# A change to a kernel

A Trainium2 kernel in Tile. Each change is traced through the code before it is run; then its result is given, and at the end why.

## The inputs

The reference program's inputs, by name, type and shape:

~~~text
L0_attn_x: float32 [4, 512, 256]
L0_attn_Wq_down: float32 [256, 48]
L0_attn_q_norm_w: float32 [48]
L0_attn_Wq_up: float32 [48, 2048]
L0_attn_Wq_rope: float32 [256, 1024]
L0_attn_Wkv_down: float32 [256, 64]
L0_attn_kv_norm_w: float32 [64]
L0_attn_Wk_up: float32 [64, 2048]
L0_attn_Wv_up: float32 [64, 2048]
L0_attn_Wk_rope: float32 [256, 1024]
L0_attn_Wout: float32 [2048, 256]
L0_ffn_gate_w: float32 [16, 256]
L0_ffn_W1: float32 [16, 176, 256]
L0_ffn_W2: float32 [16, 256, 176]
L0_ffn_W3: float32 [16, 176, 256]
L0_ffn_Ws1: float32 [352, 256]
L0_ffn_Ws2: float32 [256, 352]
L0_ffn_Ws3: float32 [352, 256]
L0_c: float32 [4, 256]
L0_wmod: float32 [256, 1536]
~~~

## The kernel

This version passes the check below. Parts that the changes do not touch are left out, as marked.

~~~python
from collections import deque
from contextlib import ExitStack
import numpy as np
import concourse.bass as bass
import concourse.tile as tile
from concourse import mybir
from concourse.bass import ts
from concourse.masks import make_identity
from concourse._compat import with_exitstack
F32 = mybir.dt.float32
I32 = mybir.dt.int32
AF = mybir.ActivationFunctionType
ALU = mybir.AluOpType
AX = mybir.AxisListType
PSUM = bass.MemoryType.PSUM
DRAM = bass.MemoryType.DRAM
P = 128
B, S, D = 4, 512, 256
NT = S // P
KD = D // P
H, HD, RD = 16, 128, 64
NPAIR = H // 2
DQ, DKV = 48, 64
E, I = 16, 176
NG, TOPG, TOPK = 4, 2, 4
SH = 2 * I
NB = B * NT
T = B * S
# ... lines 29 to 40 stand in the diff
AHEAD = 3
MW = (3, 7)
THETA = 10000.0
SCALE = (HD + RD) ** -0.5
SWAP = [i ^ 1 for i in range(32)]
@with_exitstack
def adaln_block(ctx: ExitStack, tc: tile.TileContext, a: dict):
    nc = tc.nc
    const = ctx.enter_context(tc.tile_pool(name="const", bufs=1))
    ident = const.tile([P, P], F32, name="ident")
    make_identity(nc, ident)
# ... lines 52 to 63 stand in the diff
    nc.vector.memset(half, -0.5)
    dram = ctx.enter_context(tc.tile_pool(name="dram", bufs=1, space=DRAM))
    xs = dram.tile([XS, ROW], F32, name="xs")
    ys = dram.tile([T * TOPK, D], F32, name="ys")
    modd = dram.tile([B, 4, D], F32, name="modd")
    h2d = dram.tile([B, P, KD, S], F32, name="h2d")
    tabs = [dram.tile([n, 2], I32, name=f"tab{i}") for i, n in enumerate((EARLY, NTILE - EARLY))]
    used = dram.tile([1, E], I32, name="used")
    rdd = dram.tile([B * NPAIR, 2 * NT, P], F32, name="rdd")
    fill = const.tile([P, ROW], F32, name="fill")
    taken = const.tile([P, E], F32, name="taken")
    psum = ctx.enter_context(tc.tile_pool(name="psum", bufs=2, space=PSUM))
    one = ctx.enter_context(tc.tile_pool(name="one", bufs=1))
    mw0 = ctx.enter_context(tc.tile_pool(name="mw0", bufs=MW[0]))
    x_dram = a["x"].rearrange("b (t p) d -> p (b t) d", p=P)
    out_dram = a["out"].rearrange("b (t p) d -> p (b t) d", p=P)
    def rsqrt(out, var, n):
        nc.gpsimd.tensor_tensor(out, var, half[:, 0:n], ALU.pow)
    def norm(pool, b, name, tag, out):
        st = pool.tile([P, NT, 6], F32, tag="st", name=f"st_{name}")
        mv = pool.tile([P, NT, 2], F32, tag="mv", name=f"mv_{name}")
# ... lines 85 to 92 stand in the diff
        rsqrt(rs, ve, NT)
# ... lines 94 to 101 stand in the diff
            )
            if t % 2:
                yield
    routed = {}
    rows = {}
    def spread(b):
        rows[b] = one.tile([P, 3, D], F32, tag="rows", name=f"rows_{b}")
        nc.sync.dma_start(rows[b], modd[b : b + 1, 0:3, :].to_broadcast([P, 3, D]))
    def rank(name, s, n, out):
        r = one.tile([P, NT, n], F32, tag="rk", name=f"rk_{name}")
        out.append(r)
        for t in range(0, NT, 2):
            shape = [P, 2, n, n]
# ... lines 115 to 133 stand in the diff
        xn = xn[0]
        h2T = one.tile([P, KD, S], F32, tag="h2T", name=f"h2T_{b}")
        engine = nc.gpsimd if b < B - 1 else nc.vector
# ... lines 137 to 153 stand in the diff
                nc.tensor.matmul(
                    pg[:, t, :], h2T[:, k, ts(t, P)], gw[:, k, :],
                    start=(k == 0), stop=(k == KD - 1),
                )
        yield
        s = one.tile([P, NT, E], F32, tag="s", name=f"s_{b}")
# ... lines 160 to 170 stand in the diff
        yield from rank(f"g{b}", gs, NG, gm)
        gm = gm[0]
        nc.vector.tensor_scalar(gm, gm, float(TOPG), None, ALU.is_lt)
        ms = one.tile([P, NT, E], F32, tag="ms", name=f"ms_{b}")
        nc.vector.tensor_tensor(
            ms.rearrange("p t (g e) -> p t g e", g=NG),
            s.rearrange("p t (g e) -> p t g e", g=NG),
            gm.unsqueeze(3).to_broadcast([P, NT, NG, E // NG]), ALU.mult,
        )
        r = []
        yield from rank(f"e{b}", ms, E, r)
# ... lines 182 to 198 stand in the diff
            sv[:, :, 0, :], pp, first.unsqueeze(1).to_broadcast([P, NT, E]), ALU.add
        )
        nc.vector.tensor_tensor(sel, sel, s, ALU.mult)
        tot = one.tile([P, NT], F32, tag="tot", name=f"tot_{b}")
        nc.vector.tensor_reduce(tot, sel, AX.X, ALU.add)
        rt = one.tile([P, NT], F32, tag="rt", name=f"rt_{b}")
        nc.vector.reciprocal(rt, tot)
        nc.vector.tensor_tensor(
            sv[:, :, 1, :], sel, rt.unsqueeze(2).to_broadcast([P, NT, E]), ALU.mult
        )
        yield
        shape = [P, NT, TOPK, E]
        eq = one.tile(shape, F32, tag="eq", name=f"eqk_{b}")
        nc.vector.tensor_tensor(
# ... lines 213 to 251 stand in the diff
        n_tiles = NTILE - EARLY if late else EARLY
        pn = psum.tile([P, E], F32, tag="st", bufs=4, name=f"pn_{late}")
        nc.tensor.matmul(pn, ones, run, start=True, stop=True)
        yield
        def small(name, w, dt=F32):
            return one.tile([P, w], dt, tag=f"sch_{name}", name=f"{name}_{late}")
        v = nc.vector
        ni = small("ni", E, I32)
# ... lines 260 to 266 stand in the diff
        v.tensor_copy(n, ni)
        if late:
            v.tensor_tensor(n, n, taken, ALU.subtract)
        m = one.tile([P, E, E], F32, tag="gr", name=f"m_{late}")
        v.tensor_tensor(m, before, n.unsqueeze(1).to_broadcast([P, E, E]), ALU.mult)
        yield
        starts = small("starts", E)
        v.tensor_reduce(starts, m, AX.X, ALU.add)
        ends = small("ends", E)
        v.tensor_tensor(ends, starts, n, ALU.add)
        done = small("done", E + 1)
        v.memset(done[:, 0:1], 1.0)
        v.tensor_scalar(done[:, 1:], ends, number, None, ALU.is_le)
        er = small("er", 2)
        v.tensor_reduce(er[:, 0:1], done[:, 1:], AX.X, ALU.add)
        yield
        its = small("its", E)
        v.tensor_tensor(its, done[:, 0:E], done[:, 1:], ALU.subtract)
        if late:
            v.tensor_tensor(starts, starts, taken, ALU.subtract)
        else:
            v.tensor_scalar(taken, starts, -1.0, float(EARLY), ALU.mult, ALU.add)
            v.tensor_scalar(taken, taken, 0.0, None, ALU.max)
            v.tensor_tensor(taken, taken, n, ALU.min)
        v.tensor_tensor(its, its, starts, ALU.mult)
        past = small("past", 1)
        v.tensor_reduce(past, its, AX.X, ALU.add)
        yield
        v.tensor_tensor(past, number, past, ALU.subtract)
        v.tensor_scalar(past, past, float(P), None, ALU.mult)
        v.scalar_tensor_tensor(er[:, 1:2], er[:, 0:1], float(CAP), past, ALU.mult, ALU.add)
        v.tensor_scalar(er[:, 1:2], er[:, 1:2], float(E * CAP), None, ALU.min)
# ... lines 299 to 314 stand in the diff
            tc.add_to_no_dep_group("late", d.ins)
    order = ExitStack()
    order.enter_context(
        tc.manual_schedule(engines={getattr(mybir.EngineType, e) for e in ("PE", "DVE", "Activation", "SP")})
    )
    with ExitStack() as actx:
        aw = actx.enter_context(tc.tile_pool(name="aw", bufs=1))
        big = actx.enter_context(tc.tile_pool(name="big", bufs=2))
        tmp = actx.enter_context(tc.tile_pool(name="tmp", bufs=2))
        wdown = aw.tile([P, KD, DKV + DQ], F32, name="wdown")
# ... lines 325 to 328 left out
        cq = aw.tile([P, NT, P], F32, name="cq")
        wvo = aw.tile([P, NPAIR, D], F32, name="wvo")
        qn = aw.tile([DQ, 1], F32, name="qn")
        kvn = aw.tile([P, 1], F32, name="kvn")
        cT = aw.tile([P, KD, B], F32, name="cT")
        sc = aw.tile([P, KD, B], F32, name="sc")
        kb = [aw.tile([P, 2, S], F32, name=f"kb{i}") for i in range(2)]
        ckT = aw.tile([P, S], F32, name="ckT")
        wm = a["wmod"].rearrange("(k p) n -> p k n", p=P)
        room = tmp.tile([P, 4, KD, 2 * D], F32, tag="et", name="room", bufs=1)
        wmod = [room[:, i] for i in range(3)]
        wk = room[:, 3].rearrange("p k n -> p (k n)").rearrange("p (h r) -> p h r", r=DKV)
        wq = one.tile([P, H, DQ], F32, tag="h2T", name="wq")
        wv = [one.tile([P, H // 2, DKV], F32, tag="hr", name=f"wv{i}", bufs=2) for i in range(2)]
        wo = tmp.tile([P, H, D], F32, tag="a", name="wo")
        nc.sync.dma_start(cT, a["cT"].rearrange("(k p) b -> p k b", p=P))
        nc.sync.dma_start(x[:, 0:NT, :], x_dram[:, 0:NT, :])
        nc.sync.dma_start(wmod[0], wm[:, :, 0 : 2 * D])
        nc.sync.dma_start(wdown, a["wdown"].rearrange("(k p) n -> p k n", p=P))
        nc.sync.dma_start(kvn, a["kvn"])
# ... lines 349 to 357 left out
        nc.sync.dma_start(wo, a["wo"].rearrange("(h p) d -> p h d", p=P))
        nc.vector.memset(run, 0.0)
        nc.gpsimd.memset(wqk, 0.0)
        nc.gpsimd.memset(cq, 0.0)
        def rest():
            for i in range(2):
                nc.sync.dma_start(wmod[1 + i], wm[:, :, (2 + 2 * i) * D : (4 + 2 * i) * D])
# ... lines 365 to 371 stand in the diff
            pm = psum.tile([P, 4, B], F32, tag="st", bufs=4, name="pm")
            for m in range(4):
                for k in range(KD):
                    nc.tensor.matmul(
                        pm[:, m, :], wmod[0][:, k, ts(m, P)], sc[:, k, :],
                        start=(k == 0), stop=(k == KD - 1),
                    )
            nc.vector.tensor_copy(modT, pm)
            nc.vector.tensor_scalar(modT[:, 2:4, :], modT[:, 2:4, :], 1.0, None, ALU.add)
        def absorb():
            for g in range(2):
                pq = psum.tile([DQ, NPAIR, DKV], F32, tag="st", bufs=4, name=f"pwqk_{g}")
# ... lines 384 to 388 left out
                nc.vector.tensor_scalar(
                    wqk[0:DQ, ts(g, NPAIR // 2), :].rearrange("p j (i r) -> p (j i) r", i=2),
                    pq, qn, SCALE, ALU.mult, ALU.mult,
                )
        def gates():
            for g in range(NPAIR // 2):
                pv = psum.tile([P, 2, D], F32, tag="st", bufs=4, name=f"pwvo_{g}")
# ... lines 396 to 402 left out
                nc.vector.tensor_scalar(wvo[:, ts(g, 2), :], pv, kvn, None, ALU.mult)
            mod = one.tile([B, 4, D], F32, tag="h2T", name="mod")
            for i in range(2):
                pg = psum.tile([B, 2, D], F32, tag="st", bufs=4, name=f"pg_{i}")
# ... lines 407 to 413 left out
            nc.vector.tensor_scalar(mod[:, 2], mod[:, 2], 1.0, None, ALU.add)
            for i in (0, 3):
                yield
                g = mod[:, i]
                sign = tmp.tile([B, D], F32, tag="sign", name=f"sign_{i}", bufs=1)
                nc.vector.tensor_scalar(sign, g, 0.0, 2.0, ALU.is_ge, ALU.mult)
                nc.vector.tensor_scalar(sign, sign, -1.0, None, ALU.add)
                nc.vector.tensor_tensor(g, g, sign, ALU.mult)
                nc.vector.scalar_tensor_tensor(g, g, 0.25, sign, ALU.max, ALU.mult)
            nc.sync.dma_start(modd, mod)
            nc.sync.dma_start(fill, a["fill"])
            nc.sync.dma_start(xs[E * CAP : XS, :], fill)
        st = {}
        def down(b):
# ... lines 428 to 435 stand in the diff
                    nc.tensor.transpose(pt[:, ts(t, P)], xn[:, t, ts(k, P)], ident)
                yield
# ... lines 438 to 444 stand in the diff
                    nc.tensor.matmul(
                        pd[:, t, :], hT[:, k, ts(t, P)], wdown[:, k, :],
                        start=(k == 0), stop=(k == KD - 1),
                    )
            yield
# ... lines 450 to 482 stand in the diff
        def keys(i):
            for s in range(2):
                r = slice(s * 64, s * 64 + 64)
                nc.gpsimd.tensor_copy(kb[i][r, s, :], ckT[r, :])
        def turned(b, j, which):
            d = st[b]
            if which == "q":
                d["qb"][j] = big.tile([P, 2, S], F32, tag="qb", name=f"qb_{b}_{j}")
            w, dst = (wqr, d["qb"][j]) if which == "q" else (wkr, kb[j % 2])
            pp = psum.tile([P, S], F32, tag="proj", name=f"pp{which}_{b}_{j}")
            for k in range(KD):
                nc.tensor.matmul(
                    pp, w[:, k, ts(j, P)], d["hT"][:, k, :], start=(k == 0), stop=(k == KD - 1)
                )
            t0 = tmp.tile([P, S], F32, tag="t0", name=f"t0{which}_{b}_{j}", bufs=1)
            nc.scalar.copy(t0, pp)
            def after():
                t1 = tmp.tile([P, S], F32, tag="t1", name=f"t1{which}_{b}_{j}", bufs=1)
                nc.gpsimd.tensor_tensor(t1, t0, rope[:, 0, :], ALU.mult)
                t2 = tmp.tile([P, S], F32, tag="t2", name=f"t2{which}_{b}_{j}", bufs=1)
                nc.vector.tensor_tensor(t2, pp, rope[:, 1, :], ALU.mult)
                t3 = tmp.tile([P, S], F32, tag="t3", name=f"t3{which}_{b}_{j}")
                nc.vector.stream_shuffle(t3, t2, SWAP)
                nc.gpsimd.tensor_tensor(dst[64:128, 0, :], t1[64:128, :], t3[64:128, :], ALU.add)
                nc.gpsimd.tensor_tensor(dst[0:64, 1, :], t1[0:64, :], t3[0:64, :], ALU.add)
            return after
        def absorbed(b, j):
            d = st[b]
            qb = d["qb"][j]
            pa = psum.tile([P, S], F32, tag="proj", name=f"pa_{b}_{j}")
            nc.tensor.matmul(pa, wqk[:, j, :], d["cqT"], start=True, stop=True)
            nc.scalar.copy(qb[0:64, 0, :], pa[0:64, :])
            nc.scalar.copy(qb[64:128, 1, :], pa[64:128, :])
        def score(b, j, slot):
            s, t = divmod(slot, NT)
            pc = psum.tile([P, S], F32, tag="st", bufs=4, name=f"psc_{b}_{j}_{slot}")
            nc.tensor.matmul(
                pc, st[b]["qb"][j][:, s, ts(t, P)], kb[j % 2][:, s, :], start=True, stop=True
            )
            return pc
        def soft(g, slot, pc):
            nm = tmp.tile([P, 1], F32, tag="nm", name=f"nm_{g}_{slot}", bufs=4)
            nc.vector.tensor_reduce(nm, pc, AX.X, ALU.max, negate=True)
            if slot == 0:
                den[g] = tmp.tile([P, 2 * NT], F32, tag="den", name=f"den_{g}", bufs=2)
                at[g] = tmp.tile([P, NT, 2, NT, NT, 32], F32, tag="a", name=f"a_{g}")
            if g < LASTP:
                e = tmp.tile([P, S], F32, tag="e", name=f"e_{g}_{slot}", bufs=4)
            else:
                e = at[g].rearrange("p l s h t j -> p (l s h t j)")[:, ts(slot, S)]
            nc.scalar.activation(e, pc, AF.Exp, bias=nm, accum_out=den[g][:, slot : slot + 1])
            es[g, slot] = e
            def after():
                s, t = divmod(slot, NT)
                if g == LASTP:
                    rd = tmp.tile([P, 1], F32, tag="rd1", name=f"rd_{g}_{slot}", bufs=4)
                    nc.vector.reciprocal(rd, den[g][:, slot : slot + 1])
                    nc.vector.tensor_scalar(e, e, rd, None, ALU.mult)
                    return
                nc.vector.transpose(
                    at[g][:, :, s, :, t, :].rearrange("p l h j -> p h l j"),
                    e.rearrange("p (h l j) -> p h l j", l=NT, j=32),
                )
                if slot == 2 * NT - 1:
                    move(g)
            return after
        def move(g):
# ... lines 550 to 553 left out
            for q in range(NT):
                for l in range(NT):
                    nc.sync.dma_start(
                        et[g][ts(l, 32), q].rearrange("p s h n -> p (s h n)"),
                        at[g][ts(q, 32), l].rearrange("p s h t j -> p (s h t j)"),
                    )
        def everywhere(g):
            pr = psum.tile([2 * NT, P], F32, tag="st", bufs=4, name=f"prd_{g}")
            nc.tensor.transpose(pr, rds[g], ident)
            rdT = tmp.tile([2 * NT, P], F32, tag="rdT", name=f"rdT_{g}", bufs=1)
            rdb[g] = tmp.tile([P, S], F32, tag="rdb", name=f"rdb_{g}", bufs=1)
            def after():
                nc.scalar.copy(rdT, pr)
                nc.sync.dma_start(rdd[g], rdT)
                for s in range(2):
                    nc.sync.dma_start(
                        rdb[g][ts(s, 64), :],
                        rdd[g, ts(s, NT), :].rearrange("t p -> (t p)").unsqueeze(0).to_broadcast([64, S]),
                    )
            return after
        def flip(g, s, k, vector):
            pt = psum.tile([P, S], F32, tag="st", bufs=4, name=f"ptr_{g}_{s}_{k}")
# ... lines 576 to 583 left out
            else:
                nc.scalar.copy(out, pt)
        def values(g):
            b, j = pairs[g]
            d = st[b]
            cx = psum.tile([P, S], F32, tag="proj", name=f"cx_{g}")
            for k in range(NT):
                for s in range(2):
                    nc.tensor.matmul(
                        cx[s * 64 : s * 64 + 64, :].rearrange("p (q n) -> p q n", q=NT),
                        d["ckv"][:, k, 0, :], et[g][:, :, s, k, :],
                        start=(k == 0), stop=(k == NT - 1),
                    )
            def after():
# ... lines 598 to 602 left out
                else:
                    nc.vector.tensor_tensor(
                        out, v, rdb[g].rearrange("p (t q j) -> p q t j", q=NT, j=32), ALU.mult
                    )
            return after
        def project(g, t):
            b, j = pairs[g]
            d = st[b]
            if (j, t) == (0, 0):
                d["po"] = [
                    psum.tile([P, 2, D], F32, tag=f"po{t2}", bufs=1, name=f"po_{b}_{t2}")
# ... lines 614 to 623 left out
                start=False, stop=(j == NPAIR - 1 and t % 2 == 1),
            )
            if j == NPAIR - 1 and t % 2:
                o = one.tile([P, 2, D], F32, tag=("gr", "eq")[t2], name=f"o_{b}_{t2}")
                nc.vector.tensor_tensor(
                    o, d["po"][t2], rows[b][:, 0, :].unsqueeze(1).to_broadcast([P, 2, D]), ALU.mult
                )
# ... lines 631 to 657 stand in the diff
        turned_k = turned(0, 0, "k")
        for _ in first_down:
            pass
        turned_k()
        keys(0)
        absorbed(0, 0)
        rest()
        steps["route"].append(gates())
        pairs = [(b, j) for b in range(B) for j in range(NPAIR)]
        LASTP = len(pairs) - 1
        den, at, es, et, rds, rdb = {}, {}, {}, {}, {}, {}
        then_do = []
        ahead = None
        for g, (b, j) in enumerate(pairs):
            then = pairs[g + 1] if g < LASTP else None
            for slot in range(2 * NT):
                if (j, slot) == (2 if b == 0 else 0, 0) and b + 1 < B:
                    steps["down"].append(down(b + 1))
                if (j, slot) == (2, 1) and b:
                    steps["route"].append(route(b - 1))
                if (j, slot) == (6, 0):
                    spread(b)
                todo, then_do = then_do, []
                pc = ahead or score(b, j, slot)
                ahead = None
                turn = soft(g, slot, pc)
                for f in todo:
                    f()
                then_do.append(turn)
                if slot == 0 and g > 1:
# ... lines 688 to 695 stand in the diff
                        keys(0)
                if then is not None:
                    if slot == 1:
                        then_do.insert(0, turned(*then, "k"))
                    if slot == 2:
# ... lines 701 to 712 stand in the diff
            f()
        values(LASTP - 1)()
        step_all("route")
        for k in range(NT):
            for s in range(2):
                flip(LASTP, s, k, s == 1)
            project(LASTP - 1, k)
# ... lines 720 to 723 left out
    mt = ctx.enter_context(tc.tile_pool(name="mt", bufs=2))
    found = {}
    def look_up(i):
        late = int(i >= EARLY)
        at = i - EARLY * late
        n = min(AHEAD, (NTILE - EARLY if late else EARLY) - at)
        _, v = nc.values_load_multi_w_load_instructions(
            tabs[late][at : at + n, :].rearrange("i c -> (i c)").unsqueeze(0),
            engines=[mybir.EngineType.SP], min_val=0, max_val=E * CAP,
            skip_runtime_bounds_check_because="both are clamped where they are computed",
        )
        for k in range(n):
            e = nc.s_assert_within(
                v[2 * k], 0, E - 1, skip_runtime_bounds_check_because="clamped where it is computed"
            )
            found[i + k] = e, v[2 * k + 1]
    def load(i):
        late = int(i >= EARLY)
        if i not in found:
            look_up(i)
        e, r = found.pop(i)
        pool = mw0 if i % sum(MW) < MW[0] else mw
        we = pool.tile([P, KD * 2 * I], F32, tag="we", name=f"we_{i}")
        nc.sync.dma_start(we, a["we"][bass.ds(e, 1)].rearrange("o p n -> p (o n)"))
        wl = pool.tile([I2, 2 * D], F32, tag="wl", name=f"wl_{i}")
        nc.sync.dma_start(wl, a["wl"][bass.ds(e, 1)].rearrange("o p n -> p (o n)"))
        xt = pool.tile([P, ROW], F32, tag="xt", name=f"xt_{i}")
        d = nc.sync.dma_start(xt, xs[bass.ds(r, P), :])
        if not late:
            tc.declare_no_dep(d.ins, group="late", reason="the last batch's rows come behind these")
            tc.add_to_no_dep_group("early", d.ins)
        return xt, we, wl
    def turn(xt, i):
        px = psum.tile([P, KD, P], F32, tag="st", bufs=4, name=f"px_{i}")
# ... lines 758 to 762 left out
    def hidden(i, xT, we):
        ph = psum.tile([P, 2 * I], F32, tag="proj", name=f"ph_{i}")
# ... lines 765 to 771 left out
        nc.vector.tensor_tensor(g, g, ph[:, I:], ALU.mult)
        return g
    def back(i, g):
        pg = psum.tile([I2, 2, P], F32, tag="st", bufs=4, name=f"pgT_{i}")
# ... lines 776 to 778 left out
        nc.scalar.copy(gT, pg)
        return gT
    def output(i, gT, xt, we, wl):
        py = psum.tile([P, D], F32, tag=f"po{i % 2}", bufs=1, name=f"py_{i}")
        for f in range(2):
            nc.tensor.matmul(py, gT[:, f, :], wl[:, ts(f, D)], start=(f == 0), stop=(f == 1))
        y = mt.tile([P, D], F32, tag="y", name=f"y_{i}", bufs=12)
        nc.scalar.activation(y, py, AF.Copy, scale=xt[:, D : D + 1])
        s = nc.gpsimd.indirect_dma_start(
            out=ys[:, :],
            out_offset=bass.IndirectOffsetOnAxis(ap=xt[:, D + 1 : D + 2].bitcast(I32), axis=0),
            in_=y, in_offset=None, bounds_check=T * TOPK - 1, oob_is_err=False,
        )
        tc.declare_no_dep(s.ins, group="out", reason="each row is written once")
        tc.add_to_no_dep_group("out", s.ins)
    loaded, turned, g = {}, {}, {}
    ws13 = mt.tile([P, KD, 2 * SH], F32, name="ws13", bufs=1)
    ws2 = mt.tile([P, NFS, D], F32, name="ws2", bufs=1)
    gb = mt.tile([P, B, D], F32, name="gb", bufs=1)
    h2T = []
    late_rows = [mt.tile([P, TOPK, ROW], F32, tag=f"h{t}", name=f"hl_{t}", bufs=1) for t in range(NT)]
    last = route(B - 1)
    for i in range(-2, NTILE):
        if i + 2 < NTILE:
            loaded[i + 2] = load(i + 2)
            turned[i + 2] = turn(loaded[i + 2][0], i + 2)
        if i >= 0:
            gT = back(i, g.pop(i))
        if 0 <= i + 1 < NTILE:
            g[i + 1] = hidden(i + 1, turned.pop(i + 1), loaded[i + 1][1])
        if i >= 0:
# ... lines 810 to 816 stand in the diff
            nc.sync.dma_start(ws13, a["ws13"].rearrange("(k p) n -> p k n", p=P))
            nc.sync.dma_start(
                ws2[:, 0 : NFS - 1, :], a["ws2"][0 : (NFS - 1) * P, :].rearrange("(f p) d -> p f d", p=P)
            )
            nc.sync.dma_start(ws2[0:LASTS, NFS - 1, :], a["ws2"][(NFS - 1) * P : SH, :])
            nc.sync.dma_start(gb, modd[:, 3, :].unsqueeze(0).to_broadcast([P, B, D]))
            for b in range(B):
                h2T.append(mt.tile([P, KD, S], F32, tag=f"h{b}", name=f"h2_{b}", bufs=1))
                nc.sync.dma_start(h2T[b], h2d[b])
    order.close()
    def combine(t):
        yt = mt.tile([P, TOPK, D], F32, tag="yt", name=f"yt_{t}", bufs=4)
        nc.sync.dma_start(
            yt, ys[t * P * TOPK : (t + 1) * P * TOPK, :].rearrange("(p k) d -> p k d", k=TOPK)
        )
        nc.vector.tensor_tensor(yt[:, 0:2, :], yt[:, 0:2, :], yt[:, 2:4, :], ALU.add)
        nc.gpsimd.tensor_tensor(yt[:, 0, :], yt[:, 0, :], yt[:, 1, :], ALU.add)
        nc.vector.tensor_tensor(yt[:, 0, :], yt[:, 0, :], gb[:, t // NT, :], ALU.mult)
        nc.gpsimd.tensor_tensor(x[:, t, :], x[:, t, :], yt[:, 0, :], ALU.add)
    def shared(b):
        gs = []
        for f in range(NFS):
            m = P if f < NFS - 1 else LASTS
            p = [psum.tile([P, S], F32, tag=("st", "proj")[i], bufs=(4, 2)[i], name=f"ps{i}_{b}_{f}") for i in range(2)]
            for i in range(2):
                for k in range(KD):
                    nc.tensor.matmul(
                        p[i][0:m, :], ws13[:, k, i * SH + f * P : i * SH + f * P + m], h2T[b][:, k, :],
                        start=(k == 0), stop=(k == KD - 1),
                    )
            g = mt.tile([P, S], F32, tag="sg", name=f"sg_{b}_{f}", bufs=6)
            nc.scalar.activation(g[0:m, :], p[0][0:m, :], AF.Silu)
            nc.vector.tensor_tensor(g[0:m, :], g[0:m, :], p[1][0:m, :], ALU.mult)
            gs.append(g)
        for t in range(NT):
            pz = psum.tile([P, D], F32, tag="st", bufs=4, name=f"pz_{b}_{t}")
# ... lines 853 to 857 left out
            z = mt.tile([P, D], F32, tag="z", name=f"z_{b}_{t}", bufs=4)
            nc.vector.tensor_tensor(z, pz, gb[:, b, :], ALU.mult)
            nc.vector.tensor_tensor(z, z, x[:, b * NT + t, :], ALU.add)
            nc.sync.dma_start(out_dram[:, b * NT + t, :], z)
    for b in range(B):
# ... lines 863 to 865 left out
def _rope_tables():
    f32 = np.float32
    freqs = f32(1.0) / f32(THETA) ** (np.arange(0, RD, 2, dtype=f32) / f32(RD))
    ang = np.outer(np.arange(S, dtype=f32), freqs.astype(f32)).astype(f32).astype(np.float64)
    cos = np.repeat(np.cos(ang).T, 2, axis=0)
    sin = np.repeat(np.sin(ang).T, 2, axis=0)
    sin[1::2] *= -1.0
    both = np.stack([np.tile(cos, (2, 1)), np.tile(sin, (2, 1))], axis=1)
    return np.ascontiguousarray(both.astype(f32))
def kernel(**inputs):
    import concourse.bacc as bacc
    from concourse.bass_utils import run_bass_kernel_spmd
    v = {k: np.asarray(t) for k, t in inputs.items()}
    def swap_pairs(w):
        return w.reshape(D, NPAIR, 2, RD)[:, :, ::-1].reshape(D, H * RD)
    w13 = np.concatenate([v["L0_ffn_W1"], v["L0_ffn_W3"]], axis=1).transpose(0, 2, 1)
    w2 = v["L0_ffn_W2"].transpose(0, 2, 1)
    fill = np.zeros((P, ROW), np.float32)
    fill[:, D + 1] = np.full(P, NOWHERE, np.int32).view(np.float32)
    token = np.arange(T, dtype=np.int32).reshape(NB, P).T
    arrays = {
# ... lines 887 to 889 left out
        "wdown": np.concatenate([v["L0_attn_Wkv_down"], v["L0_attn_Wq_down"]], axis=1),
        "qn": v["L0_attn_q_norm_w"].reshape(DQ, 1),
        "kvn": np.tile(v["L0_attn_kv_norm_w"], 2).reshape(P, 1),
        "wqr": swap_pairs(v["L0_attn_Wq_rope"]),
        "wkr": swap_pairs(v["L0_attn_Wk_rope"]),
        "wqT": v["L0_attn_Wq_up"].T,
        "wkT": v["L0_attn_Wk_up"].T,
        "wvT": v["L0_attn_Wv_up"].T,
        "wo": v["L0_attn_Wout"],
        "gw": v["L0_ffn_gate_w"].T,
        "ws13": np.concatenate([v["L0_ffn_Ws1"], v["L0_ffn_Ws3"]]).T,
        "ws2": v["L0_ffn_Ws2"].T,
# ... lines 902 to 916 stand in the diff
    nc = bacc.Bacc("TRN2", target_bir_lowering=False, num_devices=1)
    aps = {
        k: nc.dram_tensor(f"in_{k}", t.shape, mybir.dt.from_np(t.dtype), kind="ExternalInput").ap()
        for k, t in arrays.items()
    }
    aps["out"] = nc.dram_tensor("out_x", (B, S, D), F32, kind="ExternalOutput").ap()
    with tile.TileContext(nc) as tc:
# ... lines 924 to 926 left out
~~~

## The check

Each version is built for the chip and then run in the instruction-level simulator with its race detector on. The run must end, and the outputs must be finite and agree with the reference within bounds. A version can fail by a data race, a semaphore race, a deadlock, NaN or inf, wrong values, a read of memory that it has not written, or a refusal by the build. The simulator fills memory that was never written with NaN and refuses most reads of bytes that still belong to an earlier tile. Tile gives a tile its slot at its first write; tiles of one tag take their slots in the order in which the code first writes them, while other ready work may be reordered; a deadlock over slots is found when the kernel is built. The race detector takes semaphore waits and drains, with what follows from them, as order. Queue order serves between TensorE's matmuls and transposes, except in the row-tile case below; on another engine it does not order a compute instruction's write after an earlier compute instruction's read, whatever the distance. It also counts as data races, when nothing orders them, two engines on one PSUM bank and 32-partition quadrant, reads included; two matmuls from different row tiles of one tiling mode into one bank and quadrant; and two Pool instructions in which different Q7 cores both read or both write the same 16 partitions, the cores being counted from each operand's start partition. A wait on an engine's compute instruction covers its earlier compute instructions. Most reads of SBUF or PSUM bytes last written under another tensor's name are refused, padding included.

## Change 1, to the kernel above

~~~diff
--- before.py
+++ after.py
@@ -29,12 +29,15 @@
 I2 = I // 2
 NFS = (SH + P - 1) // P
 LASTS = SH - (NFS - 1) * P
+LAG = 2
 CAP = T + P
 XS = E * CAP + P
 NTILE = (T * TOPK + E * (P - 1)) // P
 EARLY = -((E * (P - 1) - (T - S) * TOPK) // P)
 ROW = D + 2
 NOWHERE = 1 << 20
+BIG = 2.0**60
+TINY = 2.0**-120
 LN_EPS = 1e-5
 RMS_EPS = 1e-6
 ROUTE_STEPS = 2
@@ -52,12 +55,13 @@
     x = const.tile([P, B * NT, D], F32, name="x")
     gw = const.tile([P, KD, E], F32, name="gw")
     before = const.tile([P, E, E], F32, name="before")
+    tie = const.tile([P, E, E], F32, name="tie")
     tri = const.tile([P, P], F32, name="tri")
     ones = const.tile([P, P], F32, name="ones")
     kth = const.tile([P, TOPK, E], F32, name="kth")
     first = const.tile([P, E], F32, name="first")
     number = const.tile([P, 1], F32, name="number")
-    dest = const.tile([P, NB, TOPK], I32, name="dest")
+    dest = const.tile([P, NB, TOPK, 2], I32, name="dest")
     modT = const.tile([P, 4, B], F32, name="modT")
     run = const.tile([P, E], F32, name="run")
     half = const.tile([P, 2 * NT], F32, name="half")
@@ -85,8 +89,7 @@
         for t in range(NT):
             nc.vector.bn_stats(st[:, t, :], x[:, b * NT + t, :])
             nc.vector.bn_aggr(mv[:, t, :], st[:, t, :])
-            if t == 1:
-                yield
+            yield
         ve = pool.tile([P, NT], F32, tag="ve", name=f"ve_{name}")
         nc.vector.tensor_scalar(ve, mv[:, :, 1], LN_EPS, None, ALU.add)
         rs = pool.tile([P, NT], F32, tag="rs", name=f"rs_{name}")
@@ -94,8 +97,9 @@
         nb = pool.tile([P, NT], F32, tag="nb", name=f"nb_{name}")
         xn = pool.tile([P, NT, D], F32, tag=tag, name=f"xn_{name}")
         out.append(xn)
-        yield
+        yield LAG
         nc.vector.scalar_tensor_tensor(nb, mv[:, :, 0], -1.0, rs, ALU.mult, ALU.mult)
+        yield
         for t in range(NT):
             nc.scalar.activation(
                 xn[:, t, :], x[:, b * NT + t, :], AF.Identity, bias=nb[:, t : t + 1], scale=rs[:, t : t + 1]
@@ -115,19 +119,28 @@
             sj = s[:, t : t + 2].unsqueeze(2).to_broadcast(shape)
             si = s[:, t : t + 2].unsqueeze(3).to_broadcast(shape)
             gr = one.tile(shape, F32, tag="gr", name=f"gr_{name}_{t}")
-            eq = one.tile(shape, F32, tag="eq", name=f"eq_{name}_{t}")
-            nc.vector.tensor_tensor(gr, sj, si, ALU.is_gt)
-            nc.vector.tensor_tensor(eq, sj, si, ALU.is_equal)
+            nc.vector.tensor_tensor(gr, sj, si, ALU.subtract)
             if n > NG:
                 yield
             nc.vector.tensor_tensor(
-                eq, eq, before[:, 0:n, 0:n].unsqueeze(1).to_broadcast(shape), ALU.mult
-            )
-            nc.vector.tensor_tensor(gr, gr, eq, ALU.add)
+                gr, gr, tie[:, 0:n, 0:n].unsqueeze(1).to_broadcast(shape), ALU.is_gt
+            )
             if n > NG:
                 yield
             nc.vector.tensor_reduce(r[:, t : t + 2], gr, AX.X, ALU.add)
             yield
+    def scatter(row, to, b):
+        def go():
+            i = nc.gpsimd.indirect_dma_start(
+                out=xs[:, :], out_offset=bass.IndirectOffsetOnAxis(ap=to, axis=0),
+                in_=row, in_offset=None, bounds_check=XS - 1, oob_is_err=False,
+            )
+            tc.declare_no_dep(i.ins, group="scatter", reason="each row is written once")
+            tc.add_to_no_dep_group("scatter", i.ins)
+            tc.declare_no_dep(i.ins, group="pad", reason="those rows are no token's")
+            if b == B - 1:
+                tc.add_to_no_dep_group("late", i.ins)
+        return go
     def route(b):
         xn = []
         yield from norm(one, b, f"f{b}", "xn", xn)
@@ -137,17 +150,15 @@
         for t in range(NT):
             engine.tensor_tensor(xn[:, t, :], xn[:, t, :], rows[b][:, 2, :], ALU.mult)
             engine.tensor_tensor(xn[:, t, :], xn[:, t, :], rows[b][:, 1, :], ALU.add)
-            if b == B - 1 or t % 2:
-                yield
-        yield
+            yield LAG if t == NT - 1 else 0
         for k in range(KD):
             pt = psum.tile([P, S], F32, tag="st", bufs=4, name=f"pf_{b}_{k}")
             for t in range(NT):
                 nc.tensor.transpose(pt[:, ts(t, P)], xn[:, t, ts(k, P)], ident)
             yield
             nc.scalar.copy(h2T[:, k, :], pt)
-        nc.sync.dma_start(h2d[b], h2T)
-        yield
+            yield LAG * k
+        nc.scalar.dma_start(h2d[b], h2T)
         pg = psum.tile([P, NT, E], F32, tag="st", bufs=4, name=f"pgate_{b}")
         for t in range(NT):
             for k in range(KD):
@@ -160,11 +171,12 @@
         if b < B - 1:
             nc.scalar.activation(s, pg, AF.Exp, scale=-1.0)
             yield
-            nc.vector.tensor_scalar(s, s, 1.0, None, ALU.add)
+            nc.vector.tensor_scalar(s, s, 1.0, 1.0 / BIG, ALU.add, ALU.mult)
             nc.vector.reciprocal(s, s)
         else:
             nc.scalar.activation(s, pg, AF.Sigmoid)
-        yield
+            yield
+            nc.vector.tensor_scalar(s, s, BIG, None, ALU.mult)
         gs = one.tile([P, NT, NG], F32, tag="gs", name=f"gs_{b}")
         nc.vector.tensor_reduce(gs, s.rearrange("p t (g e) -> p t g e", g=NG), AX.X, ALU.max)
         gm = []
@@ -182,17 +194,23 @@
         r = r[0]
         sel = one.tile([P, NT, E], F32, tag="sel", name=f"sel_{b}")
         nc.vector.tensor_scalar(sel, r, float(TOPK), None, ALU.is_lt)
-        upto = one.tile([P, NT + 1, E], F32, tag="upto", name=f"upto_{b}")
-        nc.vector.tensor_copy(upto[:, 0, :], run)
-        for t in range(NT):
-            nc.vector.tensor_tensor(upto[:, t + 1, :], upto[:, t, :], sel[:, t, :], ALU.add)
-        nc.vector.tensor_copy(run, upto[:, NT, :])
+        yield LAG
+        pp = psum.tile([P, NT, E], F32, tag="st", bufs=4, name=f"ppos_{b}")
+        nc.tensor.matmul(pp, tri, sel, start=True, stop=False)
+        nc.tensor.matmul(
+            pp, ones, run.unsqueeze(1).to_broadcast([P, NT, E]), start=False, stop=False
+        )
+        for t in range(NT - 1):
+            nc.tensor.matmul(
+                pp[:, t + 1 :, :], ones, sel[:, t, :].unsqueeze(1).to_broadcast([P, NT - 1 - t, E]),
+                start=False, stop=(t == NT - 2),
+            )
+        yield
+        sums = one.tile([P, E], F32, tag="sums", name=f"sums_{b}")
+        nc.vector.tensor_reduce(sums, sel.rearrange("p t e -> p e t"), AX.X, ALU.add)
+        nc.vector.tensor_tensor(run, run, sums, ALU.add)
         if b == B - 1:
             yield from schedule(1)
-        yield
-        pp = psum.tile([P, NT, E], F32, tag="st", bufs=4, name=f"ppos_{b}")
-        nc.tensor.matmul(pp, tri, sel, start=True, stop=False)
-        nc.tensor.matmul(pp, ones, upto[:, 0:NT, :], start=False, stop=True)
         yield
         sv = one.tile([P, NT, 2, E], F32, tag="sv", name=f"sv_{b}")
         nc.vector.tensor_tensor(
@@ -213,39 +231,36 @@
             eq, r.unsqueeze(2).to_broadcast(shape), kth.unsqueeze(1).to_broadcast(shape),
             ALU.is_equal,
         )
-        sw = one.tile([P, 2, NT, TOPK], F32, tag="sw", name=f"sw_{b}")
+        yield
+        sw = one.tile([P, NT, TOPK], F32, tag="sw", name=f"sw_{b}")
+        to = dest[:, b * NT : (b + 1) * NT]
         for i in range(2):
             m = one.tile(shape, F32, tag="gr", name=f"mk_{b}_{i}")
             nc.vector.tensor_tensor(
                 m, eq, sv[:, :, i, :].unsqueeze(2).to_broadcast(shape), ALU.mult
             )
-            nc.vector.tensor_reduce(sw[:, i], m, AX.X, ALU.add)
+            nc.vector.tensor_reduce(
+                (sw, to[:, :, :, 0].bitcast(F32))[i], m, AX.X, ALU.add
+            )
             yield
         si = one.tile([P, NT, TOPK], I32, tag="si", name=f"si_{b}", bufs=2)
-        nc.vector.tensor_copy(si, sw[:, 0])
-        yield
-        for t in range(NT):
-            for k2 in range(0, TOPK, 2):
-                if b < B - 1:
-                    h = one.tile([P, 2, ROW], F32, tag="hr", name=f"hr_{b}_{t}_{k2}", bufs=2)
-                else:
-                    h = late_rows[t][:, k2 : k2 + 2, :]
-                nc.scalar.copy(h[:, :, 0:D], xn[:, t, :].unsqueeze(1).to_broadcast([P, 2, D]))
-                nc.vector.tensor_copy(h[:, :, D], sw[:, 1, t, k2 : k2 + 2])
-                nc.vector.tensor_copy(h[:, :, D + 1].bitcast(I32), dest[:, b * NT + t, k2 : k2 + 2])
-                yield "scatter"
-                for k in range(2):
-                    i = nc.gpsimd.indirect_dma_start(
-                        out=xs[:, :],
-                        out_offset=bass.IndirectOffsetOnAxis(ap=si[:, t, k2 + k : k2 + k + 1], axis=0),
-                        in_=h[:, k, :], in_offset=None, bounds_check=XS - 1, oob_is_err=False,
-                    )
-                    tc.declare_no_dep(i.ins, group="scatter", reason="each row is written once")
-                    tc.add_to_no_dep_group("scatter", i.ins)
-                    tc.declare_no_dep(i.ins, group="pad", reason="those rows are no token's")
-                    if b == B - 1:
-                        tc.add_to_no_dep_group("late", i.ins)
-                yield
+        nc.vector.tensor_copy(si, sw)
+        yield
+        filled = []
+        for t, k2 in [(t, k2) for t in range(NT) for k2 in range(0, TOPK, 2)] + [(None, None)]:
+            if filled:
+                for i in filled.pop():
+                    i()
+            if t is None:
+                break
+            if b < B - 1:
+                h = one.tile([P, 2, ROW], F32, tag="hr", name=f"hr_{b}_{t}_{k2}", bufs=2)
+            else:
+                h = late_rows[t][:, k2 : k2 + 2, :]
+            nc.scalar.copy(h[:, :, 0:D], xn[:, t, :].unsqueeze(1).to_broadcast([P, 2, D]))
+            nc.vector.tensor_copy(h[:, :, D:].bitcast(I32), to[:, t, k2 : k2 + 2, :])
+            filled.append([scatter(h[:, k, :], si[:, t, k2 + k : k2 + k + 1], b) for k in range(2)])
+            yield "scatter"
         if b == B - 2:
             yield from schedule(0)
     def schedule(late):
@@ -260,7 +275,6 @@
         if late:
             ui = small("ui", E, I32)
             v.tensor_tensor(ui, pn, first, ALU.add)
-            nc.sync.dma_start(used, ui[0:1, :])
         v.tensor_scalar(ni, pn, float(P - 1) if late else 0.0, None, ALU.add)
         v.tensor_scalar(ni, ni, 7, None, ALU.arith_shift_right)
         n = small("n", E)
@@ -299,16 +313,19 @@
         v.tensor_scalar(er[:, 0:1], er[:, 0:1], float(E - 1), None, ALU.min)
         ei = small("ei", 2, I32)
         v.tensor_copy(ei, er)
-        nc.sync.dma_start(tabs[late], ei[0:n_tiles, :])
+        yield LAG
+        nc.scalar.dma_start(tabs[late], ei[0:n_tiles, :])
+        if late:
+            nc.scalar.dma_start(used, ui[0:1, :])
     def pad(g):
         _, v = nc.values_load_multi_w_load_instructions(
             used[:, ts(g, NT)], engines=[mybir.EngineType.SP], min_val=0, max_val=E * CAP,
             skip_runtime_bounds_check_because="at most T tokens choose an expert",
         )
         for i, r in enumerate(v):
-            to = xs[bass.ds(r, P - 1), :]
+            to = xs[bass.ds(r, P), :]
             to = bass.AP(to.tensor, to.offset, to.ap, dep_tracking_offset=(NT * g + i) * CAP * ROW)
-            d = nc.sync.dma_start(to, fill[0 : P - 1, :])
+            d = nc.sync.dma_start(to, fill)
             tc.declare_no_dep(d.ins, group="scatter", reason="these rows are no token's")
             tc.declare_no_dep(d.ins, group="early", reason="early tiles hold tokens alone")
             tc.add_to_no_dep_group("pad", d.ins)
@@ -365,7 +382,7 @@
             for b in range(1, B):
                 nc.sync.dma_start(x[:, ts(b, NT), :], x_dram[:, ts(b, NT), :])
             nc.sync.dma_start(gw, a["gw"].rearrange("(k p) n -> p k n", p=P))
-            for t, n in ((before, "before"), (tri, "tri"), (ones, "ones"), (kth, "kth"), (first, "first"), (number, "number"), (dest, "dest")):
+            for t, n in ((before, "before"), (tie, "tie"), (tri, "tri"), (ones, "ones"), (kth, "kth"), (first, "first"), (number, "number"), (dest, "dest")):
                 nc.sync.dma_start(t, a[n])
         def modulate():
             nc.scalar.activation(sc, cT, AF.Silu)
@@ -428,8 +445,9 @@
             hT = big.tile([P, KD, S], F32, tag="hT", name=f"hT_{b}")
             d = st[b] = dict(hT=hT, qb={}, ctxT={})
             xn = []
-            yield from norm(one, b, f"a{b}", "xn", xn)
+            yield from norm(one, b, f"a{b}", "h2T" if b else "xn", xn)
             xn = xn[0]
+            yield LAG
             for k in range(KD):
                 pt = psum.tile([P, S], F32, tag="st", bufs=4, name=f"pt_{b}_{k}")
                 for t in range(NT):
@@ -438,7 +456,7 @@
                 nc.scalar.activation(
                     hT[:, k, :], pt, AF.Identity, bias=modT[:, k, b : b + 1], scale=modT[:, 2 + k, b : b + 1]
                 )
-            yield
+            yield LAG
             pd = psum.tile([P, NT, DKV + DQ], F32, tag="st", bufs=4, name=f"pd_{b}")
             for t in range(NT):
                 for k in range(KD):
@@ -450,33 +468,37 @@
             cr = one.tile([P, NT, DKV + DQ], F32, tag="cr", name=f"cr_{b}")
             nc.scalar.copy(cr, pd)
             yield
-            sq = one.tile([P, NT, DKV + DQ], F32, tag="sq", name=f"sq_{b}")
+            sq = one.tile([P, NT, DKV + DQ], F32, tag="eq", name=f"sq_{b}")
             nc.vector.tensor_tensor(sq, cr, cr, ALU.mult)
             yield
             ss = one.tile([P, 2, NT], F32, tag="ss", name=f"ss_{b}")
             nc.vector.tensor_reduce(ss[:, 0, :], sq[:, :, 0:DKV], AX.X, ALU.add)
             nc.vector.tensor_reduce(ss[:, 1, :], sq[:, :, DKV:], AX.X, ALU.add)
+            yield
             nc.vector.tensor_scalar(ss[:, 0, :], ss[:, 0, :], 1.0 / DKV, RMS_EPS, ALU.mult, ALU.add)
             nc.vector.tensor_scalar(ss[:, 1, :], ss[:, 1, :], 1.0 / DQ, RMS_EPS, ALU.mult, ALU.add)
             rr = one.tile([P, 2, NT], F32, tag="rr", name=f"rr_{b}")
             rsqrt(rr.rearrange("p c t -> p (c t)"), ss.rearrange("p c t -> p (c t)"), 2 * NT)
-            yield
+            yield LAG
             ckv = d["ckv"] = big.tile([P, NT, 2, DKV], F32, tag="ckv", name=f"ckv_{b}")
-            rk = rr[:, 0, :].unsqueeze(2).to_broadcast([P, NT, DKV])
-            for i in range(2):
-                nc.vector.tensor_tensor(ckv[:, :, i, :], cr[:, :, 0:DKV], rk, ALU.mult)
-            yield
+            shape = [P, NT, 2, DKV]
+            nc.vector.tensor_tensor(
+                ckv, cr[:, :, 0:DKV].unsqueeze(2).to_broadcast(shape),
+                rr[:, 0, :].unsqueeze(2).unsqueeze(3).to_broadcast(shape), ALU.mult,
+            )
+            yield
+            nc.vector.tensor_tensor(
+                cq[:, :, 0:DQ], cr[:, :, DKV:], rr[:, 1, :].unsqueeze(2).to_broadcast([P, NT, DQ]), ALU.mult
+            )
+            yield LAG
             pk = psum.tile([P, S], F32, tag="st", bufs=4, name=f"pk_{b}")
             for t in range(NT):
                 nc.tensor.transpose(pk[:, ts(t, P)], ckv[:, t].rearrange("p i r -> p (i r)"), ident)
-            nc.vector.tensor_tensor(
-                cq[:, :, 0:DQ], cr[:, :, DKV:], rr[:, 1, :].unsqueeze(2).to_broadcast([P, NT, DQ]), ALU.mult
-            )
-            yield
+            yield
+            nc.scalar.activation(ckT, pk, AF.Copy, scale=kvn)
             pc = psum.tile([P, S], F32, tag="st", bufs=4, name=f"pc_{b}")
             for t in range(NT):
                 nc.tensor.transpose(pc[:, ts(t, P)], cq[:, t, :], ident)
-            nc.scalar.activation(ckT, pk, AF.Copy, scale=kvn)
             yield
             cqT = d["cqT"] = big.tile([P, S], F32, tag="cqT", name=f"cqT_{b}")
             nc.scalar.copy(cqT, pc)
@@ -631,27 +653,31 @@
                 xb = x[:, b * NT + 2 * t2 : b * NT + 2 * t2 + 2, :]
                 nc.gpsimd.tensor_tensor(xb, xb, o, ALU.add)
         steps = {"down": deque(), "route": deque()}
-        held = {}
-        def step(kind, free=True):
+        ready = {"down": (0, None), "route": (0, None)}
+        def step(kind, now, free=True, early=0):
             q = steps[kind]
             while q:
-                if held.get(kind) and not free:
-                    return
+                at, held = ready[kind]
+                if now + early < at or held and not free:
+                    return False
                 try:
-                    held[kind] = next(q[0])
-                    return
+                    n = next(q[0])
+                    ready[kind] = (now + 1 + n, None) if isinstance(n, int) else (now + 1, n)
+                    return True
                 except StopIteration:
-                    held[kind] = None
+                    ready[kind] = now, None
                     q.popleft()
+            return False
         def step_all(kind):
             while steps[kind]:
-                step(kind)
+                step(kind, 1 << 20)
+                ready[kind] = 0, None
         first_down = down(0)
-        for _ in range(5):
+        for _ in range(10):
             next(first_down)
         modulate()
         nc.gpsimd.tensor_scalar(wqr, wqr, SCALE, None, ALU.mult)
-        for _ in range(4):
+        for _ in range(2):
             next(first_down)
         turned(0, 0, "q")()
         absorb()
@@ -688,8 +714,6 @@
                     ahead = score(b, j, 1)
                     then_do.append(values(g - 2))
                 if slot == 1:
-                    if g:
-                        then_do.append(everywhere(g - 1))
                     if j == 0:
                         keys(1)
                     if j == NPAIR - 1 and then:
@@ -701,12 +725,15 @@
                         then_do.insert(0, turned(*then, "q"))
                     if slot == 3:
                         absorbed(*then)
+                if slot == 3 and g:
+                    then_do.append(everywhere(g - 1))
                 if slot >= NT and g > 1:
                     project(g - 2, slot - NT)
-                if steps["down"]:
-                    step("down")
-                else:
-                    step("route", slot not in (1, 2, 3))
+                now = 2 * NT * g + slot
+                step("down", now)
+                step("route", now, slot in (0, 6, 7))
+                if b in (0, B - 1) and slot % 2:
+                    step("route", now, early=1)
             if j == NPAIR - 2:
                 step_all("down")
         for f in then_do:
@@ -810,7 +837,8 @@
             output(i, gT, *loaded.pop(i))
         if i >= 0:
             for _ in range(ROUTE_STEPS):
-                next(last, None)
+                if next(last, None):
+                    break
         if EARLY - 8 <= i < EARLY - 8 + E // NT:
             pad(i - EARLY + 8)
         if i == EARLY + sum(MW):
@@ -902,15 +930,14 @@
         "we": np.concatenate([w13[:, :P], w13[:, P:]], axis=2),
         "wl": np.concatenate([w2[:, :I2], w2[:, I2:]], axis=2),
         "rope": _rope_tables(),
-        "before": np.ascontiguousarray(
-            np.broadcast_to(np.tril(np.ones((E, E), np.float32), -1), (P, E, E))
-        ),
+        "before": np.broadcast_to(np.tril(np.ones((E, E), np.float32), -1), (P, E, E)),
+        "tie": np.broadcast_to(np.tril(np.full((E, E), -TINY, np.float32), -1), (P, E, E)),
         "tri": np.triu(np.ones((P, P), np.float32), 1),
         "ones": np.ones((P, P), np.float32),
         "kth": np.broadcast_to(np.arange(TOPK, dtype=np.float32)[:, None], (P, TOPK, E)),
         "first": np.broadcast_to(np.arange(E, dtype=np.float32) * CAP, (P, E)),
         "number": np.arange(P, dtype=np.float32).reshape(P, 1),
-        "dest": token[:, :, None] * TOPK + np.arange(TOPK, dtype=np.int32),
+        "dest": np.stack([np.zeros((P, NB, TOPK), np.int32), token[:, :, None] * TOPK + np.arange(TOPK, dtype=np.int32)], axis=3),
         "fill": fill,
     }
     arrays = {k: np.ascontiguousarray(t) for k, t in arrays.items()}
~~~

### Trace

1. Hunks in order.
- Constants `LAG`, `BIG`, `TINY`. New const tile `tie` [P,16,16]; `dest` gains a last dimension of 2.
- `norm`: a yield per tile, plus `yield LAG`.
- `rank`: subtract, then `is_gt` against `tie`; no `eq` tile.
- `scatter` becomes a helper returning a closure.
- `route`: lags, `h2d` DMA on ACT, scores scaled by 2^60, `upto` replaced by extra matmuls into `pp`, `schedule(1)` now behind `pp`, weights reduced into `dest[..., 0]`, one int32 copy for a row's last two columns.
- `schedule`: `tabs` and `used` DMAs on ACT, at the end. `pad`: P rows instead of P-1.
- `down`: xn in tag `h2T` for b>0, `sq` in tag `eq`, one 4-D `ckv` multiply.
- `step` with `ready` times, both kinds stepped each slot; `everywhere` moved from slot 1 to slot 3; the late loop breaks on a truthy yield; host arrays `tie`, `dest`.

2. Start-up counts. `first_down` is advanced 10 times: four statistics yields, LAG, `nb`, two activation yields, `yield LAG`, then the k=0 transposes. That is exactly 10, so `modulate()` writes `modT` before `hT[:,0]` reads it. Two more calls give hT k=0 with the k=1 transposes, then hT k=1. `turned(0,0,"q")` therefore finds a full hT, and the remaining drain sets `cqT` before `absorbed(0,0)`.

3. Timeline of `down(b+1)`, b>=1, in local slots of 0 to 63. Statistics at 0-3; slot 4 yields LAG (ready 7); nb 7; activations 8, 9; slot 10 LAG; transposes 13, 14; hT done 15 with LAG; pd 18; cr 19; sq 20; sums 21; rsqrt 22 with LAG; ckv 25; cq 26 with LAG; pk 29; ckT and pc 30; cqT 31. `keys(1)` reads the old ckT at slot 1, before 30; `step_all("down")` at j=6 precedes `keys(0)` at j=7. For b=0 everything is 16 later and still before j=7.

4. Timeline of `route(b-1)` from slot 17. Norm 17-26; scale and shift 27-30; transposes 33, 35; h2T copies 34, 36; gate 39; Exp 40; group rank 41, 42; expert rank 43-48; sel 49; pp 52; sums 53; sv 54; eq 55; masks 56, 57; si 58; first row tile 59. The "scatter" gate allows slots 0, 6, 7 of each eight: 62, 63, 64, 70, 71, 72, 78, end 79. The next route starts at 81, so the single `xn` slot is free. The early=1 steps in batch 3 only bring route(2) forward.

5. Could the shared one-slot tags deadlock, as DVE and ACT keep code order? `h2T`: xn_a{b+1} is written at 8 and last read at 14; h2T_{b-1} is written from 34 and last read at 39. In batch 0 xn_a1 is written at slot 24, after `wq` and `mod`. Some `gates` lines are left out, but its printed tail has two yields and slots 0 to 15 give 24 route steps. `eq`: o_{b-1}_1 at slot 15, sq at 20-21, eqk at 55-57; never interleaved. `gr`: o at 13, rank at 41-48, masks at 56-57. The norm tags: down ends at 9, route starts at 17. Code order has each last reader before the next first writer.

6. `rows` has one slot: `spread(b)` at 48; route(b-1) reads rows at 27-30, `o` of batch b-1 at 13 and 15. Closed.

7. `everywhere(g-1)` at slot 3, its `after` at slot 4. Is rdb still held? `values(g-2)` is issued at slot 0 and its multiply runs at slot 1. The new rdb is first written at 4 and read at slot 1 of g+1. At the end, g=LASTP slot 3 issues `everywhere(LASTP-1)` before `values(LASTP-1)()`. Ordered.

8. PSUM tag `st`, four slots. Across slots at most one tile of `down`, one of `route`, plus `ahead` or `pr` is held; a transient score makes four. In the expert loop `pp` is now held across `schedule(1)` with `pn`, px and pgT: four again. Tile allocates from a pool of free slots, so a long-held `pp` blocks no successor. The bodies of `turn` and `back` are partly omitted; `back` visibly ends with its copy out.

9. `pp` arithmetic: tri·sel[t'] starts the bank; ones·run adds everywhere; t=0,1,2 add ones·sel[t] into `pp[:, t+1:, :]`. Tile t' gets run plus all earlier tiles, as `upto` gave. Only the last slice carries stop; the Trainium skill's PSUM page says `last_mm` has no observable effect, and one `first_mm` covers all 64 columns. `run` is updated after the matmul that reads it, a dependency Tile tracks.

10. Do ranks change? `tie` is -2^-120 for j<i, else 0. With scores scaled by 2^60, a nonzero difference between scores dwarfs 2^-120, and a zero one counts only for j<i: the old rule, masked zeros included. Sums near 2^62 and their reciprocals fit fp32; the weights' scale cancels in sel·rt.

11. Weights go to `to[:, :, :, 0].bitcast(F32)`, fp32 output, 4-byte elements, in the DMA-filled `dest`. `tie` and `dest` are loaded in `rest()`. The row copy is int32 to int32 of two words. Could VectorE convert it through fp32? The Trainium skill's VectorE page says integers are exact only below 2^24, but gives reinterpretation as INT32 as a same-bytes copy. Even if rounded, a weight pattern near 2^30 loses about 32 units in the last place, some 4e-6 relative; token indices are below 2^13. No material value fault either way.

12. Late loop: is `used` written before `pad`? EARLY=33, NTILE=79; pads at i=25-28, first late lookup at i=31. Iterations of `last`: statistics 0-1; LAG 2; nb and activation 3; 4-6 scaling; 7-8 transposes and copies; 9 gate and sigmoid; 10 groups; 11-13 experts; 14 sel; 15 pp and pn; 16; 17 ends with LAG; 18 issues both ACT DMAs. 18<25. Row tiles come at 21-28, the last scatters at 29, before the load of tile 33 at i=31. Closed by the count.

13. Pad with P rows: start e·CAP+count, count<=2048, end <= e·CAP+2176, the next expert's start; static bound E·CAP+P = XS. Scatters stay below count, so the undeclared order covers no shared bytes.

14. Legality and space: `ckv` is [P,4,2,64] with broadcasts, three free dimensions, all SBUF. ACT may issue these plain DMAs as HWDGE. `tie` adds 1024 bytes and `dest` 256, against about 1792 for `sq` and 320 for `upto` removed; no growth.

15. Weighing: no fault found. The riskiest new accesses are the shared `eq` and `h2T` slots with both generators running; slots 14 against 34 and 21 against 55 close them. The `used` read is closed by 18<25. Residual risk lies in omitted bodies and the four-slot `st` tag. The forecast is a pass.

Verdict before the run: it passes the check (chance of passing: 82 in 100).

### Result

The version passed the check. It also gave the right result on a Trainium2 chip.

## Why change 1 passed

A near version deadlocked:

~~~text
DeadlockException: Deadlock detected!
Tile xn_a3_2810 (needed by I-2893, InstActivation from kernel.py::104) is waiting for a slot of tag 'xn' of pool 'one' (bufs=1); all of that tag's slots are held by xn_f0_1866.
Tile pa_2_2_2954 (needed by I-2955, InstMatmult from kernel.py::529) is waiting for a slot of tag 'proj' of pool 'psum' (bufs=2); all of that tag's slots are held by ppk_2_2_2908, ppq_2_2_2934.
If the tiles on a line above must be live at the same time, raise bufs= for their tag or give some of them another tag.
  line 946, in kernel: with tile.TileContext(nc) as tc:
~~~

From that version to this one (the hunks that bear on the fault; 3 others are left out):

~~~diff
--- before.py
+++ after.py
@@ -235,25 +247,19 @@
         nc.vector.tensor_copy(si, sw)
         yield
-        for t in range(NT):
-            for k2 in range(0, TOPK, 2):
-                if b < B - 1:
-                    h = one.tile([P, 2, ROW], F32, tag="hr", name=f"hr_{b}_{t}_{k2}", bufs=2)
-                else:
-                    h = late_rows[t][:, k2 : k2 + 2, :]
-                nc.scalar.copy(h[:, :, 0:D], xn[:, t, :].unsqueeze(1).to_broadcast([P, 2, D]))
-                nc.vector.tensor_copy(h[:, :, D:].bitcast(I32), to[:, t, k2 : k2 + 2, :])
-                yield "scatter"
-                for k in range(2):
-                    i = nc.gpsimd.indirect_dma_start(
-                        out=xs[:, :],
-                        out_offset=bass.IndirectOffsetOnAxis(ap=si[:, t, k2 + k : k2 + k + 1], axis=0),
-                        in_=h[:, k, :], in_offset=None, bounds_check=XS - 1, oob_is_err=False,
-                    )
-                    tc.declare_no_dep(i.ins, group="scatter", reason="each row is written once")
-                    tc.add_to_no_dep_group("scatter", i.ins)
-                    tc.declare_no_dep(i.ins, group="pad", reason="those rows are no token's")
-                    if b == B - 1:
-                        tc.add_to_no_dep_group("late", i.ins)
-                yield
+        filled = []
+        for t, k2 in [(t, k2) for t in range(NT) for k2 in range(0, TOPK, 2)] + [(None, None)]:
+            if filled:
+                for i in filled.pop():
+                    i()
+            if t is None:
+                break
+            if b < B - 1:
+                h = one.tile([P, 2, ROW], F32, tag="hr", name=f"hr_{b}_{t}_{k2}", bufs=2)
+            else:
+                h = late_rows[t][:, k2 : k2 + 2, :]
+            nc.scalar.copy(h[:, :, 0:D], xn[:, t, :].unsqueeze(1).to_broadcast([P, 2, D]))
+            nc.vector.tensor_copy(h[:, :, D:].bitcast(I32), to[:, t, k2 : k2 + 2, :])
+            filled.append([scatter(h[:, k, :], si[:, t, k2 + k : k2 + k + 1], b) for k in range(2)])
+            yield "scatter"
         if b == B - 2:
             yield from schedule(0)
@@ -440,5 +446,5 @@
             d = st[b] = dict(hT=hT, qb={}, ctxT={})
             xn = []
-            yield from norm(one, b, f"a{b}", "xn", xn)
+            yield from norm(one, b, f"a{b}", "h2T" if b else "xn", xn)
             xn = xn[0]
             yield LAG
@@ -726,9 +732,7 @@
                 now = 2 * NT * g + slot
                 step("down", now)
-                step("route", now, slot not in (1, 2, 3))
-                if g == 0 and slot % 2:
-                    step("route", now + 1)
-                if b == B - 1 and slot == 6:
-                    step("route", now + 1)
+                step("route", now, slot in (0, 6, 7))
+                if b in (0, B - 1) and slot % 2:
+                    step("route", now, early=1)
             if j == NPAIR - 2:
                 step_all("down")
~~~

The most breakable place is the single slot of tag `xn` in pool `one`. `route(b-1)` keeps `xn_f` until its last row copy, `nc.scalar.copy(h[:, :, 0:D], xn[:, t, :]...)`. By the printed yields the copies of `route(0)` fall at local slots 59, 62, 63, 64, 70, 71, 72 and 78. The next `down` first writes its normalised tile at 64+8=72, ahead of that slot's route step. ACT order is fixed by `manual_schedule`, so on a shared tag the activation would wait for copies queued behind it. The line `"h2T" if b else "xn"` moves it: `h2T` was last read at 39.

The near version used `"xn"` for every batch. Its two-yield row loop and `slot not in (1, 2, 3)` put copies at about 73 and 77, after 72. The message names exactly this: `xn_a3_2810` waits while `xn_f0_1866` holds the slot. The `proj` line is likely a consequence: the copies freeing `ppk_2_2_2908` and `ppq_2_2_2934` stand behind the blocked activation. Retiming alone would still leave 72 and 78 (not run).

The kernel before the change also shared `xn`, but had fewer yields and no lags: the last copy falls at 63, before its write at 66. The rule, one slot against fixed order, comes from the message and the code.

The trace in hindsight. The forecast was right. Steps 3 to 5 decided it: activations at 8 and 9, `h2T` read by the route until 39, rows of `route(0)` ending at 78. Recounted, these hold, as do EARLY 33, NTILE 79, the late DMAs at iteration 18 and the last scatters at 29.

Step 4 is false where it says that the early=1 steps in batch 3 only bring route(2) forward. Those calls leave `free` at True and so pass the "scatter" gate, which also moves the last rows of `route(1)`: its copies end at 70, not 78. This harms nothing, since batch 3 has no `down`.

Step 4 compared `xn` only with the next route at 81; the nearer rival was the write at 72, which the new tag removes, and step 5 supplied that tag's order. Steps 5 and 8 leaned on partly unprinted bodies. The pass settles the doubt over `gates` and the four-slot `st` count in the build.

To carry over. When two interleaved generators are retimed and share a one-slot tag under a fixed engine order, compare the last read of each tile with the other generator's next first write, across the batch boundary as well as within a batch.
